# A change to a kernel

A Trainium2 kernel in Tile. Each change is traced through the code before it is run; then its result is given, and at the end why.

## The inputs

From the reference program:

~~~python
kernel_name = 'mk_hybrid_d2_jaxref_r8_4ea434'
~~~

The reference program's inputs, by name, type and shape:

~~~text
L0_attn_a_x: float32 [2, 1024, 128]
L0_attn_a_qkv_w: float32 [384, 128]
L0_attn_a_qkv_b: float32 [384]
L0_attn_a_out_w: float32 [128, 128]
L0_attn_a_out_b: float32 [128]
L0_attn_b_W_in: float32 [256, 128]
L0_attn_b_b_in: float32 [256]
L0_attn_b_W_s: float32 [128, 128]
L0_attn_b_b_s: float32 [128]
L0_attn_b_W_o: float32 [128, 128]
L0_attn_b_b_o: float32 [128]
L0_ffn_w_gate: int32 [384, 128]
L0_ffn_w_up: int32 [384, 128]
L0_ffn_w_down: int32 [128, 384]
L1_attn_a_W_q: float32 [128, 128]
L1_attn_a_W_k: float32 [128, 128]
L1_attn_a_W_v: float32 [128, 128]
L1_attn_a_W_o: float32 [128, 128]
L1_attn_a_W_down_kv: float32 [128, 32]
L1_attn_a_W_up_k: float32 [32, 128]
L1_attn_a_W_up_v: float32 [32, 128]
L1_attn_b_in_proj_w: float32 [560, 128]
L1_attn_b_conv_w: float32 [128, 1, 4]
L1_attn_b_conv_b: float32 [128]
L1_attn_b_out_proj_w: float32 [128, 144]
L1_attn_b_ln_g: float32 [128]
L1_attn_b_ln_b: float32 [128]
L1_attn_b_gn_g: float32 [128]
L1_attn_b_gn_b: float32 [128]
L1_attn_b_A_log: float32 [128, 16]
L1_attn_b_D: float32 [128]
L1_ffn_w1_w: float32 [512, 128]
L1_ffn_w1_s: float32 [512]
L1_ffn_w2_w: float32 [512, 128]
L1_ffn_w2_s: float32 [512]
L1_ffn_h1_w: float32 [512, 512]
L1_ffn_h1_s: float32 [512]
L1_ffn_h2_w: float32 [512, 512]
L1_ffn_h2_s: float32 [512]
L1_ffn_w3_w: float32 [128, 512]
L1_ffn_w3_s: float32 [128]
~~~

## The kernel

This version passes the check below. Parts that the changes do not touch are left out, as marked.

~~~python
import math
from contextlib import ExitStack
import numpy as np
import concourse.bacc as bacc
import concourse.bass as bass
import concourse.tile as tile
from concourse import bass_utils, mybir
from concourse._compat import with_exitstack
# ... lines 9 to 14 stand in the diff
B = 2
S = 1024
D = 128
P = 128
NT = S // P
H = 16
HD = 8
HALF = S // 2
FF0 = 384
FF1 = 512
DL = 32
DS = 16
KW = 4
EPS = 1e-5
# ... lines 29 to 37 stand in the diff
R_QKVB, R_OUTB, R_BO, R_W3S = 0, 384, 512, 640
N_ROWS = 768
@with_exitstack
def network(ctx: ExitStack, tc: tile.TileContext, i: dict, out: bass.AP):
    nc = tc.nc
    const = ctx.enter_context(tc.tile_pool(name="const", bufs=1))
    work = ctx.enter_context(tc.tile_pool(name="work", bufs=2))
    small = ctx.enter_context(tc.tile_pool(name="small", bufs=2))
    psum = ctx.enter_context(tc.tile_pool(name="psum", bufs=2, space=bass.MemoryType.PSUM))
    serial = [0]
    def name(what):
# ... lines 49 to 58 stand in the diff
    def mid(what):
        return psum.tile([P, 512], F32, tag="mid", name=name(what))
    def acc(what):
        return psum.tile([P, 512], F32, tag="acc", name=name(what))
    def flat(t):
        return t.rearrange("p a b -> p (a b)")
    X = []
    for b in range(B):
        xb = const.tile([P, NT, D], F32, name=f"x_{b}")
        for g in range(2):
# ... lines 69 to 73 left out
    def load(key, shape, engine, dtype=F32):
        t = const.tile(shape, dtype, name=key)
        engine.dma_start(out=t, in_=i[key])
        return t
    w0a = load("w0a", [P, 512], nc.scalar)
    rows = const.tile([P, N_ROWS], F32, name="rows")
    nc.scalar.dma_start(out=rows, in_=i["rows"].partition_broadcast(P))
    cols = load("cols", [P, N_COLS], nc.scalar)
    w0i = work.tile([P, 9 * P], I32, tag="w16", name="w0i", bufs=4)
    nc.gpsimd.dma_start(out=w0i, in_=i["w0ffn"])
    w0b = load("w0b", [P, 512], nc.gpsimd)
    w1a = load("w1a", [P, 544], nc.gpsimd)
# ... lines 86 to 92 stand in the diff
    make_identity(nc, ident)
    eps = const.tile([P, 1], F32, name="eps")
    nc.vector.memset(eps, EPS)
    band = const.tile([P, len(OFFSETS), NQ], F32, name="band")
# ... lines 97 to 106 stand in the diff
        out=m44, in_=m44, pattern=[[-HD, 4], [-32, 4]], compare_op=ALU.is_ge, fill=0.0,
        base=0, channel_multiplier=1,
    )
    nc.gpsimd.affine_select(
        out=m44, in_=m44, pattern=[[HD, 4], [32, 4]], compare_op=ALU.is_ge, fill=0.0,
        base=HD - 1, channel_multiplier=-1,
# ... lines 113 to 122 stand in the diff
        for t in range(NT):
# ... lines 124 to 133 stand in the diff
                y[:, t, :], x[:, t, :], mv[:, t, 0:1], rstd[:, t : t + 1], ALU.subtract, ALU.mult
            )
        return y
    def transposed(x, write):
        for g in range(2):
            ps = mid("tr")
            for t in range(4):
                nc.tensor.transpose(ps[:, t * P : (t + 1) * P], x[:, 4 * g + t, :], ident)
            write(g, ps)
    def features(x, what):
        t = w4([P, S], what)
        def write(g, ps):
            if g:
                nc.vector.tensor_copy(t[:, 512:], ps)
            else:
                nc.scalar.copy(t[:, :512], ps)
        transposed(x, write)
        return t
    def project(w, x, rows_out=P, more=()):
        ps = big("proj")
        pairs = [(w, x), *more]
        for h in range(2):
            for n, (a, c) in enumerate(pairs):
                nc.tensor.matmul(
                    ps[:rows_out, h, :], a, c[:, h * 512 : (h + 1) * 512],
                    start=n == 0, stop=n == len(pairs) - 1,
                )
        return ps
    def to_tokens(pairs, write):
        for g in range(2):
            ps = mid("tok")
            for t in range(4):
                at = slice((4 * g + t) * P, (4 * g + t + 1) * P)
                for n, (a, w) in enumerate(pairs):
                    nc.tensor.matmul(
                        ps[:, t * P : (t + 1) * P], a[:, at], w,
                        start=n == 0, stop=n == len(pairs) - 1,
                    )
            write(g, ps.rearrange("p (t d) -> p t d", d=D))
    def add_to(x):
        def write(g, ps):
            xs = x[:, 4 * g : 4 * g + 4, :]
            nc.vector.tensor_tensor(xs, xs, ps, ALU.add)
        return write
    def masked(side, dst, ps, j):
        if side:
            nc.scalar.activation(dst, ps, AF.Copy, scale=mask4[:, j : j + 1])
        else:
            nc.vector.tensor_scalar(dst, ps, mask4[:, j : j + 1], None, ALU.mult)
    def row(r, n=NT):
        return rows[:, r : r + D].unsqueeze(1).to_broadcast([P, n, D])
    def dilated(b):
        x = X[b]
        xn = layernorm(x, "xn")
        nc.gpsimd.tensor_tensor(x, x, row(R_OUTB), ALU.add)
        xp = w4([P, 2, HALF], "xp")
        def write(g, ps):
            src = ps.rearrange("p (t r) -> p r t", r=2)
            dst = xp[:, :, g * 256 : (g + 1) * 256]
            if g:
                nc.vector.tensor_copy(dst, src)
# ... lines 195 to 202 stand in the diff
                nc.tensor.matmul(
# ... lines 204 to 226 stand in the diff
            for part in range(2):
# ... lines 228 to 300 stand in the diff
        nc.gpsimd.tensor_scalar(
            w0f[:, c * FF0 : (c + 1) * FF0], w0i[:, c * FF0 : (c + 1) * FF0], 1.0 / 127.0, None, ALU.mult
        )
    def ffn0(b):
        x = X[b]
        xT = features(layernorm(x, "xn"), "xT")
        h = w16([P, 3, S], "h")
        for c in range(3):
            pg = project(w0f[:, c * P : (c + 1) * P], xT)
            g = w4([P, S], "g")
# ... lines 311 to 316 left out
    def recurrence(b):
        x = X[b]
        xn = layernorm(x, "xn")
        nc.gpsimd.tensor_tensor(x, x, xn, ALU.add)
        nc.gpsimd.tensor_tensor(x, x, row(R_BO), ALU.add)
        xT = features(xn, "xT")
        pg = project(w0b[:, 0:128], xT)
        g = w4([P, S], "gate")
        nc.scalar.activation(g, flat(pg), AF.Sigmoid, bias=col(C_BIN))
        pv = project(w0b[:, 128:256], xT)
        val = w4([P, S], "val")
        nc.vector.tensor_scalar(val, flat(pv), col(C_BIN + 1), None, ALU.add)
        a = w4([P, S], "a")
        nc.vector.tensor_scalar(a, g, -1.0, 1.0, ALU.mult, ALU.add)
        psv = project(w0b[:, 256:384], val)
        sv = w4([P, S], "sv")
        nc.scalar.activation(sv, flat(psv), AF.Tanh, bias=col(C_BS))
        bb = w4([P, S], "bb")
        nc.vector.tensor_tensor(bb, g, sv, ALU.mult)
# ... lines 336 to 451 stand in the diff
        h0 = w16([P, 4, S], "h0")
        for c in range(4):
            p1 = project(w1f[:, c * P : (c + 1) * P], xT)
            t = w4([P, S], "silu")
            nc.scalar.activation(t, flat(p1), AF.Silu, scale=col(C_S1 + c))
            p2 = project(w1f[:, FF1 + c * P : FF1 + (c + 1) * P], xT)
            nc.vector.scalar_tensor_tensor(
                h0[:, c, :], flat(p2), col(C_S2 + c), t, ALU.mult, ALU.mult
            )
        for base, scale in ((1024, C_H1), (3072, C_H2)):
            h1 = w16([P, 4, S], "h1")
            for c in range(4):
                pairs = [
                    (w1f[:, base + k * FF1 + c * P : base + k * FF1 + (c + 1) * P], h0[:, k, :])
                    for k in range(4)
                ]
# ... lines 468 to 479 stand in the diff
    gmean = const.tile([P, 8, 16], F32, name="gmean")
    nc.vector.memset(gmean, 1.0 / 16.0)
    nc.gpsimd.affine_select(
        out=gmean, in_=gmean, pattern=[[-16, 8], [0, 16]], compare_op=ALU.is_ge, fill=0.0,
        base=0, channel_multiplier=1,
    )
    nc.gpsimd.affine_select(
        out=gmean, in_=gmean, pattern=[[16, 8], [0, 16]], compare_op=ALU.is_ge, fill=0.0,
# ... lines 488 to 499 stand in the diff
        nc.gpsimd.tensor_tensor(x, x, u, ALU.add)
        hn = layernorm(u, "hn")
        hT = w4([P, S], "hT")
        def write(g, ps):
            nc.vector.tensor_scalar(
                hT[:, g * 512 : (g + 1) * 512], ps, col(C_LNG), col(C_LNB), ALU.mult, ALU.add
# ... lines 506 to 512 stand in the diff
        zs = w4([P, S], "zs")
        nc.scalar.activation(zs, flat(pz), AF.Silu)
        xc = w4([P, S], "xc")
        nc.vector.tensor_scalar(xc, xs[:, :S], col(C_CW), None, ALU.mult)
# ... lines 517 to 528 stand in the diff
        e = w4([P, S], "e")
        nc.scalar.activation(e, dt, AF.Abs)
        nc.vector.tensor_scalar(dt, dt, 0.0, None, ALU.max)
        nc.scalar.activation(e, e, AF.Exp, scale=-1.0)
        w = w4([P, S], "w")
        nc.vector.tensor_scalar(w, e, 1.0, None, ALU.add)
        lw = w4([P, S], "lw")
        nc.scalar.activation(lw, w, AF.Ln)
        nc.vector.scalar_tensor_tensor(w, w, 1.0, e, ALU.subtract, ALU.subtract)
        nc.gpsimd.tensor_tensor(dt, dt, lw, ALU.add)
# ... lines 539 to 583 stand in the diff
        gv = sm([P, 1], "gn_v")
# ... lines 585 to 596 stand in the diff
        to_tokens([(y, w1b[:, 560:688]), (ss, w1bs), (hT, w1b[:, 384:512])], add_to(x))
    def store(b):
        for g in range(2):
            nc.sync.dma_start(
# ... lines 601 to 609 stand in the diff
    n, m = w.shape[0] // P, w.shape[1]
# ... lines 611 to 620 stand in the diff
        "w0a": np.concatenate([v[a0 + "qkv_w"].T, v[a0 + "out_w"].T], 1),
        "w0ffn": np.concatenate(
            [v[f0 + "w_gate"].T, v[f0 + "w_up"].T, _stacked(v[f0 + "w_down"].T)], 1
        ),
# ... lines 625 to 632 stand in the diff
        ),
        "cols": np.concatenate(
            [_columns(v[b0 + "b_in"]), _columns(v[b0 + "b_s"]), v[b1 + "conv_w"].reshape(D, KW)]
            + [_columns(v[b1 + k]) for k in ("conv_b", "ln_g", "ln_b", "gn_g", "gn_b", "D")]
            + [v[b1 + "A_log"]]
            + [_columns(v[f1 + k]) for k in ("w1_s", "w2_s", "h1_s", "h2_s")], 1
        ),
        "rows": np.concatenate(
            [v[a0 + "qkv_b"], v[a0 + "out_b"], v[b0 + "b_o"], v[f1 + "w3_s"]]
# ... lines 642 to 654 left out
~~~

## The check

Each version is built for the chip and then run in the instruction-level simulator with its race detector on. The run must end, and the outputs must be finite and agree with the reference within bounds. A version can fail by a data race, a semaphore race, a deadlock, NaN or inf, wrong values, a read of memory that it has not written, or a refusal by the build. The simulator fills memory that was never written with NaN and refuses most reads of bytes that still belong to an earlier tile. Tile gives a tile its slot at its first write; tiles of one tag take their slots in the order in which the code first writes them, while other ready work may be reordered; a deadlock over slots is found when the kernel is built. The race detector takes semaphore waits and drains, with what follows from them, as order. Queue order serves between TensorE's matmuls and transposes, except in the row-tile case below; on another engine it does not order a compute instruction's write after an earlier compute instruction's read, whatever the distance. It also counts as data races, when nothing orders them, two engines on one PSUM bank and 32-partition quadrant, reads included; two matmuls from different row tiles of one tiling mode into one bank and quadrant; and two Pool instructions in which different Q7 cores both read or both write the same 16 partitions, the cores being counted from each operand's start partition. A wait on an engine's compute instruction covers its earlier compute instructions. Most reads of SBUF or PSUM bytes last written under another tensor's name are refused, padding included.

## Change 1, to the kernel above

~~~diff
--- before.py
+++ after.py
@@ -9,6 +9,8 @@
 from concourse.masks import make_identity
 F32 = mybir.dt.float32
 I32 = mybir.dt.int32
+F32R = mybir.dt.float32r
+BF16 = mybir.dt.bfloat16
 AF = mybir.ActivationFunctionType
 ALU = mybir.AluOpType
 AX = mybir.AxisListType
@@ -29,9 +31,11 @@
 QK_EPS = 1e-6
 WIN = 8
 LOWEST = -3.0e38
-BLOCKS = [(q0, min(104, HALF - q0), min(max(q0 - WIN, 0), HALF - P)) for q0 in range(0, HALF, 104)]
+LEAD = 12
+MAGIC = 0x5F3759DF
+NQ, NKEY = 48, 64
+BLOCKS = [(q0, min(NQ, HALF - q0), min(max(q0 - WIN, 0), HALF - NKEY)) for q0 in range(0, HALF, NQ)]
 OFFSETS = sorted({q0 - k0 for q0, _, k0 in BLOCKS})
-NQ = 104
 C_BIN, C_BS, C_CW, C_CB, C_LNG, C_LNB, C_GNG, C_GNB, C_D, C_ALOG, C_S1, C_S2, C_H1, C_H2 = (
     0, 2, 3, 7, 8, 9, 10, 11, 12, 13, 29, 33, 37, 41)
 N_COLS = 45
@@ -49,10 +53,10 @@
         serial[0] += 1
         return f"{what}_{serial[0]}"
     def w4(shape, what):
-        return work.tile(shape, F32, tag="w4", name=name(what), bufs=16)
+        return work.tile(shape, F32, tag="w4", name=name(what), bufs=12)
     def w16(shape, what):
         return work.tile(shape, F32, tag="w16", name=name(what), bufs=4)
-    def sm(shape, what, bufs=2):
+    def sm(shape, what, bufs=1):
         return small.tile(shape, F32, tag=what, name=name(what), bufs=bufs)
     def big(what):
         return psum.tile([P, 2, 512], F32, tag="big", name=name(what))
@@ -86,7 +90,8 @@
     w1up = load("w1up", [DL, 256], nc.gpsimd)
     w1f = load("w1ffn", [P, 5632], nc.sync)
     w1b = load("w1b", [P, 688], nc.gpsimd)
-    w1bs = load("w1bs", [DS, D], nc.gpsimd)
+    w1bs = load("w1bs", [P, D], nc.gpsimd)
+    w1g = load("w1g", [P, 192], nc.gpsimd)
     def col(c, n=1):
         return cols[:, c : c + n]
     ident = const.tile([P, P], F32, name="ident")
@@ -97,10 +102,12 @@
     nc.vector.memset(band, 1.0)
     for m, off in enumerate(OFFSETS):
         for sign in (1, -1):
-            nc.gpsimd.affine_select(
-                out=band[:, m, :], in_=band[:, m, :], pattern=[[-sign, NQ]],
-                compare_op=ALU.is_ge, fill=0.0, base=WIN - sign * off, channel_multiplier=sign,
-            )
+            for r in range(2):
+                at = band[NKEY * r : NKEY * (r + 1), m, :]
+                nc.gpsimd.affine_select(
+                    out=at, in_=at, pattern=[[-sign, NQ]], compare_op=ALU.is_ge, fill=0.0,
+                    base=WIN - sign * off, channel_multiplier=sign,
+                )
     m44 = const.tile([P, 4, 4], F32, name="m44")
     nc.vector.memset(m44, 1.0)
     nc.gpsimd.affine_select(
@@ -113,10 +120,31 @@
     )
     mask4 = const.tile([P, 4], F32, name="mask4")
     nc.vector.tensor_reduce(mask4, m44, AX.X, ALU.add)
-    hones = const.tile([P, 4, 32], F32, name="hones")
-    nc.vector.memset(hones, 0.0)
-    for j in range(4):
-        nc.vector.memset(hones[:, j, j * HD : (j + 1) * HD], 1.0)
+    spare = {}
+    for n in sorted({nq for _, nq, _ in BLOCKS}):
+        spare[n] = const.tile([1, 2, NKEY], F32, name=f"spare_{n}")
+        nc.vector.memset(spare[n], 0.0)
+        nc.vector.memset(spare[n][:, :, n:], 1.0)
+    unit = const.tile([1, H * (HD + 1)], F32, name="unit")
+    nc.vector.memset(unit, 1.0)
+    vds0 = []
+    for k in range(3):
+        vd = const.tile([P, H, HD + 1], F32, name=f"vd0_{k}")
+        nc.vector.memset(vd, 1.0)
+        vds0.append(vd)
+    def rsqrt(var, n):
+        v = sm([P, n], "rs_v", 2)
+        nc.vector.tensor_scalar(v, var, EPS, None, ALU.add)
+        t = sm([P, n], "rs_t", 2)
+        y = sm([P, n], "rs_y", 2)
+        nc.vector.tensor_scalar(t.bitcast(I32), v.bitcast(I32), 1, None, ALU.logical_shift_right)
+        nc.vector.tensor_scalar(y.bitcast(I32), t.bitcast(I32), -1, MAGIC, ALU.mult, ALU.add)
+        nc.vector.tensor_scalar(v, v, -0.5, None, ALU.mult)
+        for _ in range(4):
+            nc.vector.tensor_tensor(t, y, y, ALU.mult)
+            nc.vector.tensor_tensor(t, t, v, ALU.mult)
+            nc.vector.scalar_tensor_tensor(y, t, 1.5, y, ALU.add, ALU.mult)
+        return y
     def layernorm(x, what):
         st = sm([P, NT, 6], "ln_st")
         mv = sm([P, NT, 2], "ln_mv")
@@ -124,10 +152,7 @@
             nc.vector.bn_stats(st[:, t, :], x[:, t, :])
         for t in range(NT):
             nc.vector.bn_aggr(mv[:, t, :], st[:, t, :])
-        std = sm([P, NT], "ln_std")
-        nc.scalar.activation(std, mv[:, :, 1], AF.Sqrt, bias=eps)
-        rstd = sm([P, NT], "ln_rstd")
-        nc.vector.reciprocal(rstd, std)
+        rstd = rsqrt(mv[:, :, 1], NT)
         y = w4([P, NT, D], what)
         for t in range(NT):
             nc.vector.tensor_scalar(
@@ -195,8 +220,8 @@
             else:
                 nc.scalar.copy(dst, src)
         transposed(xn, write)
-        qk = w16([P, 2, 4, 256], "qk")
-        n2 = sm([P, 2, 4, 32], "n2", 1)
+        qk = [w4([P, 4, 256], "qk") for _ in range(2)]
+        n2 = sm([P, 2, 4, 32], "n2")
         for r in range(2):
             for t in range(4):
                 ps = mid("qk")
@@ -204,23 +229,24 @@
                     ps[:, :256], xp[:, r, t * P : (t + 1) * P], w0a[:, :256], start=True, stop=True
                 )
                 nc.vector.tensor_tensor(
-                    qk[:, r, t, :], ps[:, :256], rows[:, R_QKVB : R_QKVB + 256], ALU.add
-                )
-                sq = sm([P, 256], "sq", 2)
-                nc.scalar.activation(sq, qk[:, r, t, :], AF.Square)
-                nc.vector.tensor_reduce(
-                    n2[:, r, t, :], sq.rearrange("p (h e) -> p h e", e=HD), AX.X, ALU.add
-                )
-        norm = sm([P, 2, 4, 32], "norm", 1)
+                    qk[r][:, t, :], ps[:, :256], rows[:, R_QKVB : R_QKVB + 256], ALU.add
+                )
+            sq = w4([P, 4, 256], "sq")
+            nc.scalar.activation(sq, qk[r], AF.Square)
+            nc.vector.tensor_reduce(
+                n2[:, r], sq.rearrange("p t (h e) -> p t h e", e=HD), AX.X, ALU.add
+            )
+        norm = sm([P, 2, 4, 32], "norm")
         nc.scalar.activation(norm, n2, AF.Sqrt)
         nc.vector.tensor_scalar(norm, norm, QK_EPS, None, ALU.add)
-        rnorm = sm([P, 2, 4, 32], "rnorm", 1)
+        rnorm = sm([P, 2, 4, 32], "rnorm")
         nc.vector.reciprocal(rnorm, norm)
-        kT = w4([P, 2, HALF], "kT")
+        kd = w16([P, 4, 2, HALF], "kd")
+        nc.gpsimd.memset(kd, 0.0)
         qd = w16([P, 4, 2, HALF], "qd")
         for r in range(2):
             for t in range(4):
-                z = qk[:, r, t, :].rearrange("p (h e) -> p h e", e=HD)
+                z = qk[r][:, t, :].rearrange("p (h e) -> p h e", e=HD)
                 nc.gpsimd.tensor_tensor(
                     z, z, rnorm[:, r, t, :].unsqueeze(2).to_broadcast([P, 32, HD]), ALU.mult
                 )
@@ -228,73 +254,82 @@
                 ps = mid("qkT")
                 for t in range(4):
                     nc.tensor.transpose(
-                        ps[:, t * P : (t + 1) * P], qk[:, r, t, part * P : (part + 1) * P], ident
+                        ps[:, t * P : (t + 1) * P], qk[r][:, t, part * P : (part + 1) * P], ident
                     )
                 if part:
-                    nc.scalar.copy(kT[:, r, :], ps)
+                    for g in range(4):
+                        at = slice(32 * g, 32 * g + 32)
+                        nc.scalar.copy(kd[at, g, r, :], ps[at])
                 else:
                     for j in range(4):
                         masked(r, qd[:, j, r, :], ps, j)
         oT = w4([P, S], "oT")
         oTr = oT.rearrange("p (t r) -> p r t", r=2)
-        held = {}
-        def scores(r, q0, nq, k0):
+        def scores(n, q0, nq, k0):
             pv = mid("v")
-            nc.tensor.matmul(
-                pv[:, :D], xp[:, r, k0 : k0 + P], w0a[:, 256:384], start=True, stop=True
-            )
-            vd = w4([P, 4, 4, 32], "vd")
-            nc.gpsimd.memset(vd, 0.0)
-            bias = rows[:, R_QKVB + 256 : R_QKVB + 384].rearrange("p (g j e) -> p g j e", j=4, e=HD)
-            for j in range(4):
-                nc.vector.tensor_tensor(
-                    vd[:, :, j, j * HD : (j + 1) * HD],
-                    pv[:, :D].rearrange("p (g j e) -> p g j e", j=4, e=HD)[:, :, j, :],
-                    bias[:, :, j, :], ALU.add,
-                )
-            pe = w16([P, H, NQ], "pe")
-            for pair in range(2):
-                sc = big("sc")
-                for u in range(2):
-                    g = 2 * pair + u
+            for r in range(2):
+                nc.tensor.matmul(
+                    pv[NKEY * r : NKEY * (r + 1), :D], xp[:, r, k0 : k0 + NKEY], w0a[:, 256:384],
+                    start=True, stop=True,
+                )
+            vd = vds0[n % 3]
+            nc.vector.tensor_tensor(
+                vd[:, :, :HD], pv[:, :D].rearrange("p (h e) -> p h e", e=HD),
+                rows[:, R_QKVB + 256 : R_QKVB + 384].rearrange("p (h e) -> p h e", e=HD), ALU.add,
+            )
+            sc = big("sc")
+            for g in range(4):
+                for r in range(2):
+                    at = sc[NKEY * r : NKEY * (r + 1), g // 2, (g % 2) * 4 * nq : (g % 2 + 1) * 4 * nq]
                     nc.tensor.matmul(
-                        sc[:, u, : 4 * nq].rearrange("p (j q) -> p j q", j=4),
-                        kT[32 * g : 32 * g + 32, r, k0 : k0 + P],
-                        qd[32 * g : 32 * g + 32, :, r, q0 : q0 + nq],
-                        start=True, stop=True,
+                        at.rearrange("p (j q) -> p j q", j=4),
+                        kd[:, g, r, k0 : k0 + NKEY], qd[:, :, r, q0 : q0 + nq], start=True, stop=True,
                     )
-                nc.scalar.activation(
-                    pe[:, 8 * pair : 8 * pair + 8, :nq].rearrange("p (u j) q -> p u j q", u=2),
-                    sc[:, :, : 4 * nq].rearrange("p u (j q) -> p u j q", j=4),
-                    AF.Exp,
-                )
+            pe = w4([P, H, NQ], "pe")
+            nc.scalar.activation(
+                pe[:, :, :nq].rearrange("p (u h) q -> p u h q", u=2),
+                sc[:, :, : 8 * nq].rearrange("p u (h q) -> p u h q", q=nq), AF.Exp,
+            )
             m = OFFSETS.index(q0 - k0)
-            for eng, h0, h1 in ((nc.vector, 0, 5), (nc.gpsimd, 5, 8), (nc.vector, 8, 16)):
+            for eng, h0, h1 in ((nc.vector, 0, 10), (nc.gpsimd, 10, 16)):
                 eng.tensor_tensor(
                     pe[:, h0:h1, :nq], pe[:, h0:h1, :nq],
                     band[:, m, :nq].unsqueeze(1).to_broadcast([P, h1 - h0, nq]), ALU.mult,
                 )
-            held[r, q0] = vd, pe
-        def values(r, q0, nq, k0):
-            vd, pe = held.pop((r, q0))
+            return vd, pe
+        def values(q0, nq, vd, pe):
             po = acc("av")
-            for ones in (False, True):
-                for g in range(4):
-                    for j in range(4):
-                        nc.tensor.matmul(
-                            po[32 * g : 32 * g + 32, 256 * ones : 256 * ones + nq],
-                            hones[:, j, :] if ones else vd[:, g, j, :],
-                            pe[:, 4 * g + j, :nq], start=j == 0, stop=j == 3,
-                        )
-            rden = sm([P, NQ], "rden")
-            nc.vector.reciprocal(rden[:, :nq], po[:, 256 : 256 + nq])
-            nc.vector.tensor_tensor(oTr[:, r, q0 : q0 + nq], po[:, :nq], rden[:, :nq], ALU.mult)
-        steps = [(r, *block) for r in range(2) for block in BLOCKS]
-        for n, at in enumerate(steps):
-            scores(*at)
-            if n:
-                values(*steps[n - 1])
-        values(*steps[-1])
+            w = HD + 1
+            nc.tensor.matmul(
+                po[:, : H * w], spare[nq].rearrange("o r q -> o (r q)"), unit,
+                start=True, stop=False, skip_group_check=True,
+            )
+            for h in range(H):
+                for r in range(2):
+                    nc.tensor.matmul(
+                        po[NKEY * r : NKEY * r + nq, h * w : (h + 1) * w],
+                        pe[NKEY * r : NKEY * (r + 1), h, :nq], vd[NKEY * r : NKEY * (r + 1), h, :],
+                        start=False, stop=True, skip_group_check=True,
+                    )
+            pn = po[:, : H * w].rearrange("p (h e) -> p h e", e=w)
+            rden = sm([P, H], "rden0", 2)
+            nc.vector.reciprocal(rden, pn[:, :, HD])
+            ot = sm([P, H, HD], "ot", 2)
+            nc.vector.tensor_tensor(
+                ot, pn[:, :, :HD], rden.unsqueeze(2).to_broadcast([P, H, HD]), ALU.mult
+            )
+            ps = mid("oT")
+            nc.tensor.transpose(ps[:, :P], ot.rearrange("p h e -> p (h e)"), ident)
+            nc.scalar.copy(
+                oTr[:, :, q0 : q0 + nq], ps[:, :P].rearrange("p (r q) -> p r q", r=2)[:, :, :nq]
+            )
+        held = None
+        for n, (q0, nq, k0) in enumerate(BLOCKS):
+            now = (q0, nq, *scores(n, q0, nq, k0))
+            if held:
+                values(*held)
+            held = now
+        values(*held)
         to_tokens([(oT, w0a[:, 384:512])], add_to(x))
     w0f = const.tile([P, 9 * P], F32, name="w0f")
     for c in range(3):
@@ -336,116 +371,231 @@
         h = w4([P, S], "hs")
         nc.vector.tensor_tensor_scan(h, a, bb, 0.0, ALU.mult, ALU.add)
         to_tokens([(h, w0b[:, 384:512])], add_to(x))
-    NU = 2 * S - P
-    decay = const.tile([P, NU], F32, name="decay")
+    grow = const.tile([P, 2, S], F32, name="grow")
     nc.gpsimd.iota(
-        decay, pattern=[[1, NU]], base=-(S - P), channel_multiplier=-1,
+        grow[:, 0, :], pattern=[[1, S]], base=-HALF, channel_multiplier=0,
         allow_small_or_imprecise_dtypes=True,
     )
-    nc.scalar.activation(decay, decay, AF.Abs)
-    nc.scalar.activation(decay, decay, AF.Exp, scale=-0.01)
-    def full_attention(b):
-        x = X[b]
-        xT = features(layernorm(x, "xn"), "xT")
-        pq = project(w1a[:, 0:128], xT)
-        qT = w4([P, S], "qT")
-        nc.scalar.copy(qT, flat(pq))
-        pkv = project(w1a[:, 128:256], xT, more=[(w1a[:, 256:384], xT)])
-        kv = w4([P, S], "kv")
-        nc.vector.tensor_copy(kv, flat(pkv))
-        pl = project(w1a[:, 512:544], kv, rows_out=DL)
-        lat = w4([DL, S], "lat")
-        nc.scalar.copy(lat, flat(pl[:DL]))
-        pk = project(w1up[:, 0:128], lat)
-        kd = w16([P, 4, S], "kd")
-        for u in range(2):
-            for j in range(4):
-                masked(u, kd[:, j, u * 512 : (u + 1) * 512], pk[:, u, :], j)
-        vd = w16([P, NT, 4, 4, 32], "vd")
-        nc.gpsimd.memset(vd, 0.0)
-        def write(n, ps):
-            src = ps.rearrange("p t (g j e) -> p t g j e", j=4, e=HD)
-            for j in range(4):
-                dst = vd[:, 4 * n : 4 * n + 4, :, j, j * HD : (j + 1) * HD]
-                nc.vector.tensor_copy(dst, src[:, :, :, j, :])
-        to_tokens([(lat, w1up[:, 128:256])], write)
-        den, out_ps, weights, tails = {}, {}, {}, []
-        def scores(qb, h):
-            g, j = h % 4, h // 4
-            if h == 0:
-                den[qb] = sm([P, H], "den")
-            sc = big("sc")
-            for u in range(2):
+    nc.scalar.activation(grow[:, 1, :], grow[:, 0, :], AF.Exp, scale=-0.01)
+    nc.scalar.activation(grow[:, 0, :], grow[:, 0, :], AF.Exp, scale=0.01)
+    NU = 2 * S - P
+    fix = const.tile([P, NU], F32, name="fix")
+    nc.gpsimd.iota(
+        fix, pattern=[[1, NU]], base=-(S - P), channel_multiplier=-1,
+        allow_small_or_imprecise_dtypes=True,
+    )
+    nc.vector.tensor_scalar(fix, fix, 0.0, None, ALU.max)
+    nc.scalar.activation(fix, fix, AF.Exp, scale=-0.02)
+    wkv = const.tile([P, P], F32, name="wkv")
+    nc.gpsimd.tensor_tensor(wkv, w1a[:, 128:256], w1a[:, 256:384], ALU.add)
+    W = HD + 1
+    vds = []
+    for b in range(B):
+        vd = const.tile([P, NT, (H - 1) * W + 32], F32, name=f"vd_{b}")
+        nc.gpsimd.memset(vd, 1.0)
+        vds.append(vd)
+    ones = w4([32, S], "ones")
+    nc.gpsimd.memset(ones, 1.0)
+    dram = ctx.enter_context(tc.tile_pool(name="dram", bufs=1, space=bass.MemoryType.DRAM))
+    NK = 34
+    split = [
+        [dram.tile([H, NK, S], F32, name=f"split_{b}_{k}") for k in range(4)] for b in range(B)
+    ]
+    for b in range(B):
+        for k in (2, 3):
+            nc.sync.dma_start(out=split[b][k][:, 32:34, :], in_=ones)
+    def full_attention():
+        def prepare(b):
+            x = X[b]
+            xT = features(layernorm(x, "xn"), "xT")
+            def parts(ps, side, form, scale):
+                t = w4([P, S], "scaled")
+                nc.vector.scalar_tensor_tensor(
+                    t, flat(ps), scale, grow[:, form ^ side ^ 1, :], ALU.mult, ALU.mult
+                )
+                hi = w4([P, S], "hi")
+                nc.scalar.copy(hi.bitcast(F32R), t)
+                lo = w4([P, S], "lo")
+                nc.gpsimd.tensor_tensor(lo.bitcast(F32R), t, hi, ALU.subtract)
+                dst = split[b][2 * side + form]
+                for k, part in enumerate((hi, lo, hi, lo) if side else (hi, hi, lo, lo)):
+                    nc.sync.dma_start(out=dst[:, 8 * k : 8 * k + 8, :], in_=part)
+            pq = project(w1a[:, 0:128], xT)
+            parts(pq, 0, 0, 1.0 / math.sqrt(D))
+            pkv = project(wkv, xT)
+            kv = w4([P, S], "kv")
+            nc.vector.tensor_copy(kv, flat(pkv))
+            pl = project(w1a[:, 512:544], kv, rows_out=DL)
+            lat = w4([DL, S], "lat")
+            nc.scalar.copy(lat, flat(pl[:DL]))
+            pk = project(w1up[:, 0:128], lat)
+            parts(pk, 1, 0, 1.0)
+            parts(pq, 0, 1, 1.0 / math.sqrt(D))
+            parts(pk, 1, 1, 1.0)
+            def write(n, ps):
+                v = vds[b][:, 4 * n : 4 * n + 4, : H * W].rearrange("p t (h e) -> p t h e", e=W)
+                nc.vector.tensor_copy(v[:, :, :, :HD], ps.rearrange("p t (h e) -> p t h e", e=HD))
+            to_tokens([(lat, w1up[:, 128:256])], write)
+        held = {}
+        def fetch(b, pair):
+            t = w16([P, 2, 2, S], "qk")
+            for form in range(2):
+                for side in range(2):
+                    n = NK if side else 32
+                    for c in range(2):
+                        nc.sync.dma_start(
+                            out=t[64 * c : 64 * c + n, form, side, :],
+                            in_=split[b][2 * side + form][2 * pair + c, :n],
+                        )
+            held[b, pair] = t, sm([P, 2, 2, NT], "m2", 3)
+        def rows_of(t, form, side, c, n, at, cols):
+            return t[64 * c : 64 * c + n, form, side, at : at + cols].bitcast(F32R)
+        def maxima(b, pair, c, t, half):
+            qk, m2 = held[b, pair]
+            ps = mid("sc")
+            nc.tensor.matmul(
+                ps, rows_of(qk, 0, 0, c, 32, t * P, P), rows_of(qk, 0, 1, c, 32, half * 512, 512),
+                start=True, stop=True,
+            )
+            junk = work.tile([P, 512], BF16, tag="junk", name=name("junk"), bufs=2)
+            at = S - P - t * P + half * 512
+            nc.vector.tensor_tensor_reduce(
+                out=junk, in0=ps, in1=fix[:, at : at + 512], scale=1.0, scalar=LOWEST,
+                op0=ALU.mult, op1=ALU.max, accum_out=m2[:, half, c, t : t + 1],
+            )
+        def shift(b, pair):
+            qk, m2 = held[b, pair]
+            m = sm([P, 2 * NT], "m", 2)
+            nc.vector.tensor_tensor(
+                m, m2[:, 0].rearrange("p c t -> p (c t)"), m2[:, 1].rearrange("p c t -> p (c t)"),
+                ALU.max,
+            )
+            ps = mid("mT")
+            nc.tensor.transpose(ps[: 2 * NT, :P], m, ident)
+            hl = sm([2 * NT, 2, P], "mhl", 2)
+            nc.scalar.activation(hl[:, 0, :].bitcast(F32R), ps[: 2 * NT, :P], AF.Copy, scale=-1.0)
+            nc.vector.scalar_tensor_tensor(
+                hl[:, 1, :].bitcast(F32R), ps[: 2 * NT, :P], -1.0, hl[:, 0, :],
+                ALU.mult, ALU.subtract,
+            )
+            for form in (1, 0):
+                for c in range(2):
+                    for part in range(2):
+                        r = 64 * c + 32 + part
+                        nc.sync.dma_start(
+                            out=qk[r : r + 1, form, 0, :].rearrange("o (t n) -> o t n", n=P),
+                            in_=hl[NT * c : NT * c + NT, part, :],
+                        )
+        def weights(b, pair, kb, c, half):
+            qk, _ = held[b, pair]
+            sc = flat(big("sc"))
+            q0 = half * 512
+            d = min(max(kb * P - q0, 0), 512)
+            cuts = [(1, 0, d, 0), (0, d, 512 - d, d)]
+            diagonal = q0 <= kb * P < q0 + 512
+            if diagonal:
+                cuts.append((1, d, P, 512))
+            for form, at, n, to in cuts:
+                if n:
+                    nc.tensor.matmul(
+                        sc[:, to : to + n], rows_of(qk, form, 1, c, NK, kb * P, P),
+                        rows_of(qk, form, 0, c, NK, q0 + at, n), start=True, stop=True,
+                    )
+            n = 512 + P * diagonal
+            pe = w4([P, S], "pe")
+            nc.scalar.activation(pe[:, :n], sc[:, :n], AF.Exp)
+            if diagonal:
+                here, there = pe[:, d : d + P], pe[:, 512 : 512 + P]
+                nc.gpsimd.affine_select(
+                    out=here, in_=here, pattern=[[1, P]], compare_op=ALU.is_ge, fill=0.0,
+                    base=0, channel_multiplier=-1,
+                )
+                nc.gpsimd.affine_select(
+                    out=there, in_=there, pattern=[[-1, P]], compare_op=ALU.is_ge, fill=0.0,
+                    base=-1, channel_multiplier=1,
+                )
+                nc.gpsimd.tensor_tensor(here, here, there, ALU.add)
+            return pe
+        sums, outs = {}, {}
+        def values(b, pair, kb, pes):
+            if kb == 0:
+                sums[b, pair] = acc("o")
+            po = sums[b, pair]
+            for k, pe in enumerate(pes):
+                at = (2 * pair + k // 2) * W
                 nc.tensor.matmul(
-                    sc[:, u, :],
-                    qT[32 * g : 32 * g + 32, qb * P : (qb + 1) * P],
-                    kd[32 * g : 32 * g + 32, j, u * 512 : (u + 1) * 512],
-                    start=True, stop=True,
-                )
-            y = w4([P, S], "y")
-            top = sm([P, 1], "top", 4)
-            u0 = S - P - qb * P
-            nc.vector.tensor_tensor_reduce(
-                out=y, in0=flat(sc), in1=decay[:, u0 : u0 + S], scale=1.0 / math.sqrt(D),
-                scalar=LOWEST, op0=ALU.mult, op1=ALU.max, accum_out=top,
-            )
-            ntop = sm([P, 1], "ntop", 4)
-            nc.gpsimd.tensor_scalar(ntop, top, -1.0, None, ALU.mult)
-            pe = w4([P, S], "pe")
-            nc.scalar.activation(pe, y, AF.Exp, bias=ntop, accum_out=den[qb][:, 4 * g + j : 4 * g + j + 1])
-            weights[qb, h] = pe
-        def values(qb, h):
-            g, j = h % 4, h // 4
-            pe = weights.pop((qb, h))
-            if h == 0:
-                out_ps[qb] = acc("o")
-            pt = w4([P, NT, P], "pt")
-            for u in range(2):
-                ps = mid("pT")
-                for t in range(4):
-                    at = (4 * u + t) * P
-                    nc.tensor.transpose(ps[:, t * P : (t + 1) * P], pe[:, at : at + P], ident)
-                dst = flat(pt[:, 4 * u : 4 * u + 4, :])
-                if u:
-                    nc.scalar.copy(dst, ps)
-                else:
-                    nc.vector.tensor_copy(dst, ps)
-            for t in range(NT):
-                nc.tensor.matmul(
-                    out_ps[qb][32 * g : 32 * g + 32, :P], vd[:, t, g, j, :], pt[:, t, :],
-                    start=j == 0 and t == 0, stop=j == 3 and t == NT - 1,
-                )
-            if h == H - 1:
-                finish(qb)
-        def finish(qb):
-            po = out_ps.pop(qb)
-            rden = sm([P, H], "rden")
-            nc.vector.reciprocal(rden, den.pop(qb))
-            spread = sm([P, H, HD], "spread")
-            nc.vector.tensor_copy(spread, rden.unsqueeze(2).to_broadcast([P, H, HD]))
-            rb = sm([P, P], "rb")
-            oT = sm([P, P], "oTs")
-            def sums():
-                nc.tensor.transpose(po[:, P : 2 * P], spread.rearrange("p h e -> p (h e)"), ident)
-                nc.scalar.copy(rb, po[:, P : 2 * P])
-            def divide():
-                nc.vector.tensor_tensor(oT, rb, po[:, :P], ALU.mult)
-            def outwards():
-                nc.tensor.matmul(po[:, 2 * P : 3 * P], oT, w1a[:, 384:512], start=True, stop=True)
-                nc.vector.tensor_tensor(x[:, qb, :], x[:, qb, :], po[:, 2 * P : 3 * P], ALU.add)
-            tails.extend([sums, divide, outwards])
-        steps = [(qb, h) for qb in range(NT) for h in range(H)]
-        late = 2
-        for n, at in enumerate(steps):
-            scores(*at)
-            if tails:
-                tails.pop(0)()
-            if n >= late:
-                values(*steps[n - late])
-        for at in steps[-late:]:
-            values(*at)
-        for step in tails:
-            step()
+                    po[32 * k : 32 * k + 32, :], vds[b][:, kb, at : at + 32], pe[:, :512],
+                    start=kb == 0, stop=kb == NT - 1,
+                )
+            if kb == NT - 1:
+                finish(b, pair)
+        def finish(b, pair):
+            po = sums.pop((b, pair))
+            if pair == 0:
+                outs[b] = w4([P, NT, D], "att")
+            o = outs[b]
+            ev = w4([P, 512], "ev")
+            nc.scalar.copy(ev, po)
+            ps = mid("oT")
+            for t in range(4):
+                nc.tensor.transpose(ps[:, t * P : (t + 1) * P], ev[:, t * P : (t + 1) * P], ident)
+            pt = ps.rearrange("p (t k e) -> p t k e", t=4, k=4)
+            rden = sm([P, 4, 4], "rden", 2)
+            nc.vector.reciprocal(rden, pt[:, :, :, HD])
+            for half in range(2):
+                dst = o[:, 4 * half : 4 * half + 4, 16 * pair : 16 * pair + 16]
+                nc.vector.tensor_tensor(
+                    dst.rearrange("p t (c e) -> p t c e", e=HD), pt[:, :, half::2, :HD],
+                    rden[:, :, half::2].unsqueeze(3).to_broadcast([P, 4, 2, HD]), ALU.mult,
+                )
+            if pair == 7:
+                for half in range(2):
+                    ps = mid("oTT")
+                    for t in range(4):
+                        nc.tensor.transpose(
+                            ps[:, t * P : (t + 1) * P], o[:, 4 * half + t, :], ident
+                        )
+                    oT = w4([P, 512], "oT")
+                    nc.scalar.copy(oT, ps)
+                    ps = mid("tok")
+                    for t in range(4):
+                        nc.tensor.matmul(
+                            ps[:, t * P : (t + 1) * P], oT[:, t * P : (t + 1) * P],
+                            w1a[:, 384:512], start=True, stop=True,
+                        )
+                    add_to(X[b])(half, ps.rearrange("p (t d) -> p t d", d=D))
+        pairs = [(b, pair) for b in range(B) for pair in range(8)]
+        units = [
+            (at, c, t, half)
+            for at in pairs for c in range(2) for t in range(NT) for half in range(2)
+        ]
+        def ahead(n):
+            for _ in range(n):
+                if not units:
+                    return
+                at, *u = units.pop(0)
+                if at not in held:
+                    if at[1] == 0 and at[0]:
+                        prepare(at[0])
+                    fetch(*at)
+                maxima(*at, *u)
+                if not units or units[0][0] != at:
+                    shift(*at)
+        prepare(0)
+        ahead(32 + LEAD)
+        late = None
+        for at in pairs:
+            for kb in range(NT):
+                pes = []
+                for k in range(4):
+                    ahead(1)
+                    pes.append(weights(*at, kb, k // 2, k % 2))
+                if late:
+                    values(*late)
+                late = (*at, kb, pes)
+        values(*late)
+    w3 = w1f[:, 5120:].rearrange("p (k d) -> p k d", d=D)
+    nc.gpsimd.tensor_tensor(w3, w3, row(R_W3S, 4), ALU.mult)
     def ffn1(b):
         x = X[b]
         xT = features(layernorm(x, "xn"), "xT")
@@ -468,12 +618,9 @@
                 ps = project(*pairs[0], more=pairs[1:])
                 nc.scalar.activation(h1[:, c, :], flat(ps), AF.Gelu, scale=col(scale + c))
             h0 = h1
-        def write(g, ps):
-            t = sm([P, 4, D], "w3o", 2)
-            nc.vector.tensor_tensor(t, ps, row(R_W3S, 4), ALU.mult)
-            xs = x[:, 4 * g : 4 * g + 4, :]
-            nc.gpsimd.tensor_tensor(xs, xs, t, ALU.add)
-        to_tokens([(h0[:, k, :], w1f[:, 5120 + k * P : 5120 + (k + 1) * P]) for k in range(4)], write)
+        to_tokens(
+            [(h0[:, k, :], w1f[:, 5120 + k * P : 5120 + (k + 1) * P]) for k in range(4)], add_to(x)
+        )
     A = const.tile([P, DS], F32, name="A")
     nc.scalar.activation(A, col(C_ALOG, DS), AF.Exp)
     nc.vector.tensor_scalar(A, A, -1.0, None, ALU.mult)
@@ -488,12 +635,18 @@
         base=15, channel_multiplier=-1,
     )
     gm = gmean.rearrange("p a b -> p (a b)")
-    cmean = const.tile([P, DS, DS], F32, name="cmean")
-    nc.vector.memset(cmean, 1.0 / D)
+    cmean = const.tile([P, 4, 32], F32, name="cmean")
+    nc.vector.memset(cmean, 0.0)
+    for k in range(4):
+        nc.vector.memset(cmean[:, k, k : k + 1], 1.0 / D)
+    pick2 = const.tile([2 * 32, 2, 32], F32, name="pick2")
+    nc.vector.memset(pick2, 1.0)
     nc.gpsimd.affine_select(
-        out=cmean, in_=cmean, pattern=[[1, DS], [-1, DS]], compare_op=ALU.is_equal, fill=0.0,
-        base=0, channel_multiplier=0,
+        out=pick2, in_=pick2, pattern=[[32, 2], [1, 32]], compare_op=ALU.is_equal, fill=0.0,
+        base=0, channel_multiplier=-1,
     )
+    pick = const.tile([2 * 32, 32], F32R, name="pick")
+    nc.vector.tensor_tensor(pick, pick2[:, 0, :], pick2[:, 1, :], ALU.add)
     def state_space(b):
         x = X[b]
         u = layernorm(x, "xn")
@@ -506,7 +659,7 @@
             )
         transposed(hn, write)
         px = project(w1b[:, 0:128], hT)
-        xs = small.tile([P, KW - 1 + S], F32, tag="xs", name=name("xs"), bufs=1)
+        xs = w16([P, KW - 1 + S], "xs")
         nc.gpsimd.memset(xs[:, : KW - 1], 0.0)
         nc.vector.tensor_copy(xs[:, KW - 1 :], flat(px))
         pz = project(w1b[:, 128:256], hT)
@@ -517,12 +670,15 @@
         for k in range(1, KW):
             nc.vector.scalar_tensor_tensor(xc, xs[:, k : k + S], col(C_CW + k), xc, ALU.mult, ALU.add)
         nc.scalar.activation(xc, xc, AF.Silu, bias=col(C_CB))
-        pg = project(w1b[:, 544:560], hT, rows_out=DS)
-        sg = w4([DS, S], "sg")
-        nc.scalar.activation(sg, flat(pg[:DS]), AF.Sigmoid)
-        pbc = project(w1b[:, 512:544], hT, rows_out=2 * DS)
-        bc = w4([2 * DS, S], "bc")
-        nc.vector.tensor_copy(bc, flat(pbc[: 2 * DS]))
+        pg = project(w1g[:, 0:128], hT)
+        sg = w4([P, S], "sg")
+        nc.scalar.activation(sg, flat(pg), AF.Sigmoid)
+        pbc = project(w1g[:, 128:192], hT, rows_out=4 * DS)
+        bc = w4([4 * DS, S], "bc")
+        nc.scalar.copy(bc.bitcast(F32R), flat(pbc[: 4 * DS]))
+        nc.vector.tensor_tensor(
+            bc[2 * DS :].bitcast(F32R), flat(pbc[2 * DS : 4 * DS]), bc[2 * DS :], ALU.subtract
+        )
         pdt = project(w1b[:, 256:384], hT)
         dt = w4([P, S], "dt")
         nc.scalar.copy(dt, flat(pdt))
@@ -539,45 +695,50 @@
         nc.gpsimd.tensor_tensor(dt, dt, w, ALU.subtract)
         dx = w4([P, S], "dx")
         nc.vector.tensor_tensor(dx, dt, xc, ALU.mult)
-        pick = w16([2 * DS, 2 * DS, P], "pick")
-        nc.gpsimd.memset(pick, 1.0)
-        nc.gpsimd.affine_select(
-            out=pick, in_=pick, pattern=[[1, 2 * DS], [0, P]], compare_op=ALU.is_equal, fill=0.0,
-            base=0, channel_multiplier=-1,
-        )
-        y = w4([P, S], "ys")
-        mean_ps = [mid("mean"), mid("mean")]
-        for n in range(DS):
-            pb = project(pick[:, n, :], bc)
-            da = w4([P, S], "da")
-            nc.scalar.activation(da, dt, AF.Exp, scale=A[:, n : n + 1])
-            db = w4([P, S], "db")
-            nc.vector.tensor_tensor(db, dx, flat(pb), ALU.mult)
-            h = w4([P, S], "hs")
-            nc.vector.tensor_tensor_scan(h, da, db, 0.0, ALU.mult, ALU.add)
-            pc = project(pick[:, DS + n, :], bc)
+        def row_of(n):
+            ps = big("row")
             for half in range(2):
                 nc.tensor.matmul(
-                    mean_ps[half][:DS, :], cmean[:, n, :], h[:, half * 512 : (half + 1) * 512],
-                    start=n == 0, stop=n == DS - 1,
-                )
-            if n == 0:
-                nc.vector.tensor_tensor(y, h, flat(pc), ALU.mult)
-            else:
-                hc = w4([P, S], "hc")
-                nc.vector.tensor_tensor(hc, h, flat(pc), ALU.mult)
-                nc.gpsimd.tensor_tensor(y, y, hc, ALU.add)
-        ss = w4([DS, S], "ss")
+                    ps[:, half, :], pick[:, n : n + 1].to_broadcast([4 * DS, P]),
+                    bc[:, half * 512 : (half + 1) * 512].bitcast(F32R), start=True, stop=True,
+                )
+            return flat(ps)
+        y = w4([P, S], "ys")
+        mean_ps = [acc("mean"), acc("mean")]
+        for k in range(4):
+            hs = []
+            for c in range(4):
+                n = 4 * k + c
+                da = w4([P, S], "da")
+                nc.scalar.activation(da, dt, AF.Exp, scale=A[:, n : n + 1])
+                db = w4([P, S], "db")
+                nc.vector.tensor_tensor(db, dx, row_of(n), ALU.mult)
+                h = w4([P, S], "hs")
+                nc.vector.tensor_tensor_scan(h, da, db, 0.0, ALU.mult, ALU.add)
+                hs.append(h)
+                if n == 0:
+                    nc.vector.tensor_tensor(y, h, row_of(DS + n), ALU.mult)
+                else:
+                    hc = w4([P, S], "hc")
+                    nc.vector.tensor_tensor(hc, h, row_of(DS + n), ALU.mult)
+                    nc.gpsimd.tensor_tensor(y, y, hc, ALU.add)
+            for half in range(2):
+                for c in range(4):
+                    nc.tensor.matmul(
+                        mean_ps[half][32 * c : 32 * c + 32, :], cmean[:, k, :],
+                        hs[c][:, half * 512 : (half + 1) * 512], start=k == 0, stop=k == 3,
+                    )
+        ss = w4([P, S], "ss")
         for half in range(2):
             at = slice(half * 512, (half + 1) * 512)
-            nc.vector.tensor_tensor(ss[:, at], sg[:, at], mean_ps[half][:DS, :], ALU.mult)
+            nc.vector.tensor_tensor(ss[:, at], sg[:, at], mean_ps[half], ALU.mult)
         nc.vector.scalar_tensor_tensor(y, xc, col(C_D), y, ALU.mult, ALU.add)
         st = sm([P, 2, 6], "gn_st")
         for half in range(2):
             nc.vector.bn_stats(st[:, half, :], y[:, half * 512 : (half + 1) * 512])
         mv = sm([P, 2], "gn_mv")
         nc.vector.bn_aggr(mv, st)
-        pm = acc("gm")
+        pm = mid("gm")
         nc.tensor.matmul(pm[:, 0:1], gm, mv[:, 0:1], start=True, stop=True)
         gmu = sm([P, 1], "gn_mu")
         nc.vector.tensor_copy(gmu, pm[:, 0:1])
@@ -585,12 +746,9 @@
         nc.vector.tensor_tensor(gv, mv[:, 0:1], gmu, ALU.subtract)
         nc.vector.tensor_tensor(gv, gv, gv, ALU.mult)
         nc.vector.tensor_tensor(gv, gv, mv[:, 1:2], ALU.add)
-        pv = acc("gv")
+        pv = mid("gv")
         nc.tensor.matmul(pv[:, 0:1], gm, gv, start=True, stop=True)
-        gs = sm([P, 1], "gn_s")
-        nc.scalar.activation(gs, pv[:, 0:1], AF.Sqrt, bias=eps)
-        gr = sm([P, 1], "gn_r")
-        nc.vector.reciprocal(gr, gs)
+        gr = rsqrt(pv[:, 0:1], 1)
         nc.vector.tensor_tensor(gr, gr, col(C_GNG), ALU.mult)
         nc.vector.tensor_scalar(y, y, gmu, gr, ALU.subtract, ALU.mult)
         nc.vector.scalar_tensor_tensor(y, y, col(C_GNB), zs, ALU.add, ALU.mult)
@@ -601,9 +759,16 @@
                 out=out[b, g * 512 : (g + 1) * 512].rearrange("(t p) d -> p t d", p=P),
                 in_=X[b][:, 4 * g : 4 * g + 4, :],
             )
-    for stage in (dilated, ffn0, recurrence, ffn0, full_attention, ffn1, state_space, ffn1):
+    for stage in (dilated, ffn0, recurrence, ffn0):
         for b in range(B):
             stage(b)
+    full_attention()
+    ffn1(0)
+    state_space(0)
+    ffn1(1)
+    state_space(1)
+    ffn1(0)
+    ffn1(1)
     for b in range(B):
         store(b)
 def _stacked(w):
@@ -611,10 +776,15 @@
     return w.reshape(n, P, m).transpose(1, 0, 2).reshape(P, n * m)
 def _columns(v):
     return v.reshape(-1, P).T
+def _grouped(w):
+    out = np.zeros((w.shape[0], 4, 32), w.dtype)
+    out[:, :, :4] = w.reshape(-1, 4, 4).transpose(0, 2, 1)
+    return out.reshape(-1, P)
 def kernel(**v):
     v = {k: np.asarray(a) for k, a in v.items()}
     a0, b0, f0 = "L0_attn_a_", "L0_attn_b_", "L0_ffn_"
     a1, b1, f1 = "L1_attn_a_", "L1_attn_b_", "L1_ffn_"
+    in_proj = v[b1 + "in_proj_w"].T
     out_proj = v[b1 + "out_proj_w"].T
     given = {
         "x": v[a0 + "x"],
@@ -625,8 +795,9 @@
         "w0b": np.concatenate([v[b0 + "W_in"].T, v[b0 + "W_s"].T, v[b0 + "W_o"].T], 1),
         "w1a": np.concatenate([v[a1 + k] for k in ("W_q", "W_k", "W_v", "W_o", "W_down_kv")], 1),
         "w1up": np.concatenate([v[a1 + "W_up_k"], v[a1 + "W_up_v"]], 1),
-        "w1b": np.concatenate([v[b1 + "in_proj_w"].T, out_proj[:D]], 1),
-        "w1bs": out_proj[D:],
+        "w1b": np.concatenate([in_proj, out_proj[:D]], 1),
+        "w1bs": _grouped(out_proj[D:].T).T,
+        "w1g": np.concatenate([_grouped(in_proj[:, 4 * D + 2 * DS :])] + 2 * [in_proj[:, 4 * D : 4 * D + 2 * DS]], 1),
         "w1ffn": np.concatenate(
             [v[f1 + "w1_w"].T, v[f1 + "w2_w"].T]
             + [_stacked(v[f1 + k].T) for k in ("h1_w", "h2_w", "w3_w")], 1
~~~

### Trace

1. Hunks in order.
 - F32R and BF16 names; LEAD=12; NQ=48, NKEY=64; BLOCKS and OFFSETS follow.
 - w4 falls from 16 to 12 slots; sm defaults to 1.
 - w1bs becomes [P, D]; w1g is new; band is selected in two 64-partition halves.
 - hones goes; spare, unit, vd0_k and an integer rsqrt arrive.
 - dilated: qk splits in two, kd takes w16, both parities share the partitions, values use PSUM accumulation.
 - full_attention: grow, fix, vds, a DRAM split, F32R matmuls.
 - w3 is prescaled; state_space groups four states; the stage order and host packing change.

2. Blocks. q0 = 0, 48, ..., 480 gives 11 blocks, the last with nq=32. k0 is 0, then q0-8, and for 480 it is min(472, 448)=448. Offsets are 0, 8 and 32. A middle block needs keys q0-8 to q0+55, exactly 64. The last needs 472 to 511, inside 448 to 511. The band covers this.

3. Scores in dilated. `kd[:, g, r, k0 : k0 + NKEY]` is K=128, M=64 at PSUM partition 0 or 64, N=4·48=192; two g per bank end at 384 of 512. kd is zeroed and then only rows 32g..32g+31 of plane g are copied, and qd is masked by j, so head 4g+j keeps its eight rows. The Exp view (u h) maps back to 4g+j. All 128 partitions are written.

4. Does accumulation in `po` start cleanly? The spare matmul has start=True, M=128, N=144, so it writes zeros in valid rows and 1 in padding rows, and sets every bit of those columns. The head matmuls add. Rows 48..63 hold 1, so the reciprocal is finite and the transpose reads only written data.

5. Row tiles in that bank: r=0 uses rows 0..63 into quadrants 0 and 1, r=1 uses rows 64..127 into quadrants 2 and 3, so these two never share a quadrant. The spare matmul has K=1 and M=128, a different tiling mode from the 64-row ones, while the counted conflict is between row tiles of one mode. The ordering from spare to r=1 rests on queue order across a mode change. This stays a residual risk.

6. Pool halves of band: `at = band[NKEY * r ...]` makes core 0 write partitions 64..79, which core 4 later reads. Is that ordered? `band` is a pool tile, so its write-to-read order is tracked. The Pool multiply on pe reads `band`. It is ordered.

7. rsqrt. The shift is on raw bits; `-1, MAGIC` runs in fp32 and rounds by some tens of units in the seed, harmless to four Newton steps. With v=-0.5·var, (t+1.5)·y is the right step.

8. Attention algebra. Form 0 uses grow[1] for q and grow[0] for k, giving e^(-0.01(iq-ik)), right for iq≥ik; form 1 is the reverse. fix at column at+j holds the Exp of -0.02 times ik-iq clipped at 0, which corrects the maxima. In weights, kb=2, half=0: d=256, cuts are 256 columns of form 1, 256 of form 0, and 128 of form 1 at 512, in the second bank. kb=5, half=0: d=512, all form 1. The selects keep q≥k and k>q. No overlap or gap.

9. Reads of the w16 tile: side 1 fetches 34 rows including the ones, side 0 fetches 32, and shift writes rows 32 and 33 at 64c for both forms. maxima reads 32 rows, weights reads 34. Every byte is written first; units 0..43 are issued before pair 0, so shift(0) precedes weights. The DRAM blocks are pool tiles, so their write-to-read order is tracked.

10. values: the largest slice starts at 15·9=135 and ends at 167, the tile width. Each k has its own quadrant with start at kb=0, so no start clears another group's bits. finish takes k=half, half+2, matching c.

11. Slots in attention. prepare(1) is met at pop 256, which is step 212: pair 6, kb=5, k=0. Live w4 tiles are att and four late pes, leaving 7; prepare needs about four. In `big`, pq and one other are live, 2 of 2. w16 holds at most three qk of four slots; m2 has three.

12. Slots in state_space. Alive through the loop: hT, zs, xc, sg, bc, dt, dx, y, which is 8. At c=2 there are two held h plus da and db, making 12, and the scan must write a new h. Is this a deadlock? The mean matmuls that read hs[0] are written after the c loop. They depend only on hs[0], cmean and their acc banks, and mean_ps[0] and mean_ps[1] have separate slots. Ready work may be moved forward, so `cmean[:, k, :], hs[c]` for c=0 in both halves can run and release hs[0]; first writes of one tag are held to order, but these matmuls write acc, not w4. For k=1 the acc tiles already exist. A schedule exists, though it needs that reordering. This is the tightest place.

13. Means: row 32c+k holds state 4k+c; `_grouped` transposes (k, c) to c·32+k, and unused rows have zero means and zero weights. pick sums rows n and 32+n, the high part and `pbc - bc`. mean uses both acc slots; gm and gv moved to mid.

14. PSUM is 4+2+2=8 banks. SBUF in bytes: const about 83,008; work 49,152+65,536+2,048=116,736; small about 7,520; total about 207,264 against about 212,800. It fits with about 5.4 KiB left.

15. Operands. Two-tensor vector operations take at most one PSUM input; Pool touches only SBUF. The Trainium skill's PSUM page forbids a second PSUM input and any Pool access, and neither appears. F32R copies are written through F32R views and pass through F32 DMAs without a cast. Whether the builder wants more for F32R is not stated by the Trainium skill.

16. w3 is scaled once before either ffn1, so `add_to(x)` gives the same sum. The stage order per b is unchanged.

17. Weighing: no certain fault was found. The riskiest access is the new scan output in state_space under 12 w4 slots, closed by the mean matmuls being ready ahead of it; next come the spare matmul's mode change and the F32R operands. The forecast is a pass, with a slot deadlock as the main alternative.

Verdict before the run: it passes the check (chance of passing: 66 in 100).

### Result

The version passed the check.

## Why change 1 passed

A near version failed with a data race:

~~~text
PsumBankConflict: PSUM bank conflict (core 0): PE WRITE(sc_34_332) and the earlier PE WRITE(sc_34_332) both use PSUM bank 2, partitions 0-31, and nothing orders them: the earlier instruction is PE instruction #35 and engine PE is only synchronized with PE instructions through #34. PSUM collision: two Tensor Engine matmuls from different row tiles (stationary operands at SBUF partitions 0 and 32, tiling mode 32x64) write the same PSUM bank quadrant (partitions 0-63 and 0-63) without ordering. The PE array runs different row tiles of one tiling mode concurrently; on trn2 this is NRT error 1004 (PSUM_COLLISION) at 4 or more fp32 columns per matmul and silently wrong sums at 1-2 columns.
[cut]
~~~

From that version to this one:

~~~diff
--- before.py
+++ after.py
@@ -242,5 +242,6 @@
         rnorm = sm([P, 2, 4, 32], "rnorm")
         nc.vector.reciprocal(rnorm, norm)
-        kT = w4([P, 2, HALF], "kT")
+        kd = w16([P, 4, 2, HALF], "kd")
+        nc.gpsimd.memset(kd, 0.0)
         qd = w16([P, 4, 2, HALF], "qd")
         for r in range(2):
@@ -257,5 +258,7 @@
                     )
                 if part:
-                    nc.scalar.copy(kT[:, r, :], ps)
+                    for g in range(4):
+                        at = slice(32 * g, 32 * g + 32)
+                        nc.scalar.copy(kd[at, g, r, :], ps[at])
                 else:
                     for j in range(4):
@@ -281,7 +284,5 @@
                     nc.tensor.matmul(
                         at.rearrange("p (j q) -> p j q", j=4),
-                        kT[32 * g : 32 * g + 32, r, k0 : k0 + NKEY],
-                        qd[32 * g : 32 * g + 32, :, r, q0 : q0 + nq],
-                        start=True, stop=True,
+                        kd[:, g, r, k0 : k0 + NKEY], qd[:, :, r, q0 : q0 + nq], start=True, stop=True,
                     )
             pe = w4([P, H, NQ], "pe")
~~~

The easiest place to break is the scores matmul of `dilated`, because the change puts two head groups in one PSUM bank: `sc[NKEY * r : NKEY * (r + 1), g // 2, ...]` sends g=0 and g=1 to the same bank and, for r=0, the same partitions 0-63.

The line that keeps it right is `kd[:, g, r, k0 : k0 + NKEY], qd[:, :, r, q0 : q0 + nq]`. Every group contracts over all 128 partitions, so all these matmuls occupy the same rows of the array and queue order serves. `nc.gpsimd.memset(kd, 0.0)` and the copy of only `kd[at, g, r, :]` make the other groups' rows add zero.

The near version used `kT[32 * g : 32 * g + 32, ...]`, a 32-row stationary operand starting at partition 32g. Its message names two `sc_34_332` writes, from SBUF partitions 0 and 32 in mode 32x64, in bank 2. Two row tiles of one mode wrote one bank and quadrant with no order. The rule is in the message, and the Trainium skill's PSUM page states it too.

The earlier kernel also sliced `kT` by 32 rows, but wrote `sc[:, u, : 4 * nq]` with `g = 2 * pair + u`, giving each group of a pair its own bank.

On a chip. No chip run of this version is shown, and a pass in the simulator leaves that open.

The trace in hindsight. The forecast was right. Step 3 stated the deciding fact, K=128 with two g per bank and `kd` zeroed, but used it only for the values; it never said that full-height operands prevent a row-tile conflict. Step 5 applied that rule to `po` alone, and step 17 ranked slots first. The pass settles, for the checker, the doubts left open on the `w4` slots in `state_space`, the change of mode after the spare matmul, and the F32R operands. Step 12 rested on the scheduler moving the mean matmuls forward, and step 15 left the builder's F32R demands open.

To carry over. When outputs of several matmuls are packed into one PSUM bank, check each stationary operand's start partition and height: different row tiles of one mode writing the same bank and quadrant need an order that the TensorE queue does not give.
